# A change to a kernel

A Trainium2 kernel in raw Bass. Each change is traced through the code before it is run; then its result is given, and at the end why.

## The inputs

From the reference program:

~~~python
kernel_name = 'mk_hybrid_d1_jaxref_r8_9868c2'
~~~

The reference program's inputs, by name, type and shape:

~~~text
L0_attn_a_x: float32 [2, 1024, 128]
L0_attn_a_W_query: float32 [128, 128]
L0_attn_a_W_key: float32 [128, 128]
L0_attn_a_W_value: float32 [128, 128]
L0_attn_a_W_proj: float32 [128, 128]
L0_attn_a_b_proj: float32 [128]
L0_attn_b_in_proj_w: float32 [384, 128]
L0_attn_b_in_proj_b: float32 [384]
L0_attn_b_out_w: float32 [128, 128]
L0_attn_b_out_b: float32 [128]
L0_ffn_Wr: float32 [8, 128]
L0_ffn_br: float32 [8]
L0_ffn_Wl1: float32 [8, 128, 512]
L0_ffn_bl1: float32 [8, 512]
L0_ffn_Wl2: float32 [8, 256, 128]
L0_ffn_bl2: float32 [8, 128]
L0_ffn_biases_N: float32 [8]
~~~

## The kernel

This version passes the check below. Parts that the changes do not touch are left out, as marked.

~~~python
from contextlib import ExitStack
import concourse.bass as bass
from concourse import mybir
F32 = mybir.dt.float32
BF16 = mybir.dt.bfloat16
F32R = mybir.dt.float32r
ALU = mybir.AluOpType
ACT = mybir.ActivationFunctionType
AX = mybir.AxisListType
P = 128
BATCH, TOKENS, DIM = 2, 1024, 128
ROLL = 32
TILES = TOKENS // P
QUADS = BATCH * 2
QT = 4
QCOLS = QT * P
EPS = 1e-5
A_HEADS, A_DIM = 16, 8
GROUP = 4
GROUPS = A_HEADS // GROUP
UNITS = BATCH * GROUPS
PARTS = 3
PAIR_ROWS = PARTS * PARTS * A_DIM
MAX_ROWS_FROM = PAIR_ROWS + PARTS
SCORE_ROWS = MAX_ROWS_FROM + PARTS
VCOLS = A_DIM + 1
A_SCALE = float(A_DIM) ** -0.5
EXPERTS, HID = 8, 256
B_HEADS, B_DIM, WIN = 8, 16, 64
B_PAIRS = B_HEADS // 2
B_VCOLS = B_DIM + 1
WINS_PER_QUAD = QCOLS // WIN
B_SCALE = float(B_DIM) ** -0.5
NEG_BIG = -1e30
NEG_HUGE = -3e38
STEPS = []
# ... lines 37 to 40 left out
N_STEPS = len(STEPS)
DIAG = [s for s, (c, j, q, w) in enumerate(STEPS) if q == P * j]
LAST_STEP = [3, N_STEPS - 1]
ROUNDS = []
# ... lines 45 to 48 left out
N_ROUNDS = len(ROUNDS)
HALF_ROUNDS = QT * GROUP
RING = 3
PV_AFTER = 3
AHEAD = 3
def stage_plan():
# ... lines 55 to 58 left out
    def rounds_until(goal):
        nonlocal r, done1
        while r < N_ROUNDS and done1 < goal:
            plan.append(("S1", r))
            done1 += ROUNDS[r][3]
            r += 1
    for s in range(N_STEPS):
        for h in range(GROUP):
# ... lines 67 to 78 left out
            rounds_until(done2 * work)
        if not maxed and r >= HALF_ROUNDS + RING and s >= 7:
            plan.append(("MAX_NEXT", 0))
            maxed = True
# ... lines 83 to 85 left out
PLAN = stage_plan()
EARLY = {4: "NORM", 12: "TURN", 16: "ROUTER", 24: "ROUTER_EXP", 38: "WEIGHTS"}
ITEMS = [(n, f) for n in range(EXPERTS) for f in range(2)]
TURN_AT = 6
X_LOW_AT = 7
ROUTE_AT = 8
ROUTE_EXP_AT = 9
WEIGHTS_AT = 14
DOWN_LAG = 3
FINISH_AT = (1, 3, 5, 7)
Y_COPY_AT = DOWN_LAG + 1
Y_TURN_AT = DOWN_LAG + 2
Y_ADD_AT = Y_TURN_AT + 1
K_ACT, K_DVE = range(0, 4), range(4, 8)
FIRST_QK_AT, FIRST_K_AT, FIRST_V_AT = 8, 9, 14
SECOND_NORM_AT = 8
def b_plan():
    plan = []
    pairs = QUADS * QT
    for t in range(pairs + 5):
# ... lines 106 to 115 left out
        if c < QUADS:
            plan += [[("NORM", 2 * QUADS + c), ("STEPS", (2 if c + 1 < QUADS else 3) * QUADS + (c + 1) % QUADS)],
                     [("QK", c), ("K_MASK", 2 * c)], [("K_MASK", 2 * c + 1)], [("V", c)]][j]
        plan += {12: [("NORM", 3 * QUADS), ("ROUTER", 0)],
                 14: [("ROUTER_EXP", 0)], 18: [("WEIGHTS", 0)]}.get(t, [])
    return plan
B_PLAN = b_plan()
class Chain:
    def __init__(self, eng, sem):
        self.eng, self.sem, self.n = eng, sem, 0
    def add(self, ins):
        self.n += 1
        return ins.then_inc(self.sem, 1)
    def settle(self):
        if self.n:
            self.eng.wait_ge(self.sem, self.n)
def build(nc, x, w_q, w_k, w_v, w_proj, b_proj, b_in_wt, b_in_b, b_in_b_t, b_out_wt, b_out_b,
          wr_t, br, wl1, bl1_t, wl2, bl2, biases, ident, ident_bf, causal, key_rows,
          head_mask, order, out):
    with ExitStack() as ctx:
        def sb(name, shape, dt=F32):
            return ctx.enter_context(nc.sbuf_tensor(name, shape, dt))
        def sem(name):
            return ctx.enter_context(nc.semaphore(name))
        q_dram = nc.dram_tensor("q_parts", [BATCH, 2, A_HEADS, 2 * PARTS - 1, A_DIM, QCOLS], BF16).ap()
        ew_dram = nc.dram_tensor("expert_weights", [2, EXPERTS, QCOLS], F32).ap()
        k_dram = nc.dram_tensor("k_parts", [BATCH, A_HEADS, PARTS, A_DIM, TOKENS], BF16).ap()
        xs = sb("x_rolled", [P, BATCH * TILES, DIM])
        xn = sb("x_normed", [P, QT, DIM])
        xn_t = sb("x_normed_t", [P, BATCH, TOKENS + ROLL])
        ident_s = sb("ident_s", [P, P])
        ident_b = sb("ident_b", [P, P], BF16)
# ... lines 148 to 154 left out
        rstd = sb("rstd", [P, QT])
        v_s = sb("v_ones", [P, BATCH * TILES, A_HEADS, VCOLS])
        neg_max = sb("neg_max", [P, 2, GROUP, TILES])
        max_joined = sb("max_joined", [P, GROUP, QT])
        max_rest = sb("max_rest", [P, GROUP, QT])
        max_parts = sb("max_parts", [P, PARTS, GROUP, QT], BF16)
        max_t = sb("max_t", [PARTS * GROUP * QT, P], BF16)
        ctx_s = sb("ctx_s", [P, QCOLS])
        ctx_rec = sb("ctx_rec", [P, QT, GROUP])
# ... lines 164 to 172 left out
        with ExitStack() as early:
            region = early.enter_context(nc.sbuf_tensor("stacked_q_k", [P, BATCH, A_HEADS * TOKENS], F32))
            probs = early.enter_context(nc.sbuf_tensor("probs", [P, 2, GROUP, QCOLS], F32))
            scratch_from = nc.sbuf_bytes_remaining
            scratch = early.enter_context(nc.sbuf_tensor("scratch", [P, 8, QCOLS], F32))
        region_b = region[:].rearrange("p b w -> p (b w)").bitcast(BF16)
        side = A_HEADS * TOKENS
        q_rows = [region_b[0:SCORE_ROWS, (2 * b) * side:(2 * b + 1) * side]
                  .rearrange("r (c h t) -> r c h t", c=2, h=A_HEADS) for b in range(BATCH)]
        k_rows = [region_b[0:SCORE_ROWS, (2 * b + 1) * side:(2 * b + 2) * side].rearrange("r (h t) -> r h t", h=A_HEADS)
                  for b in range(BATCH)]
        part_s = scratch[:, 0:6, :].rearrange("p a q -> p (a q)").bitcast(BF16)\
            .rearrange("p (s c n q) -> p s c n q", s=2, c=2, n=PARTS)
        rest_s = scratch[:, 6:8, :]
        before = nc.sbuf_bytes_remaining
# ... lines 188 to 202 left out
        xl = sb("xn_t_lo", [P, 2, QCOLS], F32R)
        assert before - nc.sbuf_bytes_remaining <= 4 * A_HEADS * TOKENS
        silu_s = sb("silu", [P, 2, QCOLS])[:]
        gated = sb("gated", [P, 2, QCOLS])[:]
# ... lines 207 to 224 left out
        ps = ctx.enter_context(nc.psum_tensor("ps", [P, 8, QCOLS], F32))
        MISC = 7
        s_x = [sem(f"x_loaded_{c}") for c in range(QUADS)]
        s_const = sem("constants_loaded")
        s_wa = sem("attn_a_weights_loaded")
        s_dve = sem("dve_own")
        s_act = sem("act_own")
        s_pool = sem("pool_own")
        s_var = sem("variance_ready")
        s_std = sem("rstd_ready")
        s_normed = sem("quad_normed")
        s_norm_t = sem("quad_transposed")
        s_xt = sem("xn_t_written")
        s_xt_used = sem("xn_t_used")
        s_qk_psum = sem("qk_in_psum")
        s_part1 = sem("part1_ready")
        s_rest = sem("rest_ready")
        s_part2 = sem("part2_ready")
        s_part3 = sem("part3_ready")
        s_parts_out = sem("parts_stored")
        s_v_psum = sem("v_in_psum")
        s_v = sem("v_ready")
        s_ones = sem("v_ones_set")
        s_rows = [[sem(f"score_rows_loaded_{b}_{n}") for n in ("first", "rest")] for b in range(BATCH)]
        s_fixed = sem("fixed_rows_loaded")
        s_s1 = sem("round_scored")
        s_s1_read = sem("round_maxed")
        s_joined = sem("chunk_maxima_joined")
        s_maxp = sem("max_parts_ready")
        s_maxt = sem("max_transposed")
        s_maxc = sem("max_rows_copied")
        s_maxd = sem("max_rows_placed")
        s_s2 = sem("step_scored")
        s_probs = sem("exp_done")
        s_masked = sem("diagonal_masked")
        s_pv = sem("pv_done")
        s_ctx_clear = sem("ctx_bank_cleared")
        s_ctx_copied = sem("ctx_copied")
        s_ctx_t = sem("ctx_transposed")
        s_ctx_n = sem("ctx_normalised")
        s_ctxf_t = sem("ctx_tiles_transposed")
        s_ctxf = sem("ctx_t_written")
# ... lines 267 to 313 left out
        def rolled(dram, c):
            b, second = divmod(c, 2)
            full = QT - second
            t0, row = c * QT, ROLL + second * QCOLS
            yield xs[:, t0:t0 + full, :], dram[b, row:row + full * P, :].rearrange("(t p) d -> p t d", p=P)
            if second:
                row += full * P
                yield xs[0:P - ROLL, t0 + full, :], dram[b, row:TOKENS, :]
                yield xs[P - ROLL:P, t0 + full, :], dram[b, 0:ROLL, :]
        def quad_cols(c):
            return c // 2, ROLL + (c % 2) * QCOLS
        def y_bank(f):
            return 5 - f % 2
        def b_banks(c):
            return (MISC, 6) if c == 0 else (0, 1)
        def norm_bank(g):
            return 0 if g in (QUADS, 3 * QUADS) else MISC
        def norm_steps(dve, chain, g):
            c = g % QUADS
# ... lines 333 to 355 left out
        def norm_dve(dve, chain, g):
            for _ in norm_steps(dve, chain, g):
                pass
        def norm_pool(pool, g):
            pool.wait_ge(s_var, g + 1)
            if g:
                pool.wait_ge(s_normed, QT * g)
            nc.gpsimd.tensor_tensor(rstd[:], var_eps[:], minus_half[:], ALU.pow).then_inc(s_std, 1)
        def norm_pe(pe, g, bank=MISC):
            pe.wait_ge(s_normed, QT * (g + 1))
            for t in range(QT):
                ins = nc.tensor.transpose(ps[:, bank, t * P:(t + 1) * P], xn[:, t, :], ident_s[:])
            ins.then_inc(s_norm_t, 1)
        def norm_copy(act, g, r=None, bank=MISC):
            b, col = quad_cols(g % QUADS)
            act.wait_ge(s_norm_t, g + 1)
            if r is not None:
                if r >= 2:
                    act.wait_ge(s_up, 2 * len(ITEMS) * (r - 1))
                nc.scalar.copy(xh[:, r % 2, :], ps[:, bank, :]).then_inc(s_xh, 1)
            nc.scalar.copy(xn_t[:, b, col:col + QCOLS], ps[:, bank, :]).then_inc(s_xt, 1)
            if g < QUADS and g % 2:
                nc.scalar.copy(xn_t[:, b, 0:ROLL], ps[:, MISC, QCOLS - ROLL:QCOLS]).then_inc(s_xt, 1)
        PARTS_OUT = 2 * 16 * (3 * PARTS - 1)
        def xt_count(g):
            return g + 1 + (2 if g >= 3 else 1 if g >= 1 else 0)
        block = ctx.enter_context(nc.Block())
        def load_late(sp):
            sp.wait_ge(s_pv, N_STEPS * GROUPS)
            sp.dma_start(scratch[:], wl1.rearrange("n d h -> d n h")).then_inc(s_w1, 16)
            sp.dma_start(bl1_s, bl1_t).then_inc(s_w, 16)
            sp.dma_start(bl2_s[0:EXPERTS, :], bl2).then_inc(s_w, 16)
            sp.dma_start(wr_s, wr_t).then_inc(s_w, 16)
            sp.dma_start(br_s, br.partition_broadcast(P)).then_inc(s_w, 16)
            sp.dma_start(bias_s, biases.partition_broadcast(P)).then_inc(s_w, 16)
            sp.dma_start(order_s, order).then_inc(s_w, 16)
            sp.dma_start(b_win[:], b_in_wt).then_inc(s_w, 16)
            sp.dma_start(b_wout, b_out_wt).then_inc(s_w, 16)
            sp.dma_start(b_bin, b_in_b_t).then_inc(s_w, 16)
            sp.dma_start(b_bv, b_in_b[2 * DIM:3 * DIM].partition_broadcast(P)).then_inc(s_w, 16)
            sp.dma_start(b_bout, b_out_b.partition_broadcast(P)).then_inc(s_w, 16)
            sp.dma_start(mask_s, head_mask).then_inc(s_w, 16)
        def load_w2(sp):
            sp.wait_ge(s_wlo, 4)
            for f in range(2):
                sp.dma_start(scratch[:, 0:4, :].rearrange("p a (n f d) -> p (a n) f d", n=2, f=2)[:, :, f, :],
                             wl2[:, f * P:(f + 1) * P, :].rearrange("n h d -> h n d")).then_inc(s_w2, 16)
        W_PIECES = EXPERTS + EXPERTS // 2
        def w_piece(m):
            if m < EXPERTS:
                return scratch[:, m, :], w1_hi[:, m, :], w1_lo[:, m, :]
            e = slice(2 * (m - EXPERTS), 2 * (m - EXPERTS) + 2)
            raw = scratch[:, m - EXPERTS, :].rearrange("p (n f d) -> p n f d", n=2, f=2)
            return raw, w2_hi[:, e], w2_lo[:, e]
        def w_piece_at(u, sh):
            s, h = divmod(sh, GROUP)
            plain = [t for t in range(N_STEPS) if t not in DIAG]
            if u > GROUPS and h == GROUP - 1 and s in plain:
                m = (u - GROUPS - 1) * len(plain) + plain.index(s)
                return m if m < W_PIECES else None
            return None
        @block.sync
        def _(sp):
            def load_x(c):
                for dst, src in rolled(x, c):
                    sp.dma_start(dst, src).then_inc(s_x[c], 16)
            load_x(0)
            sp.dma_start(ident_s[:], ident).then_inc(s_const, 16)
            load_x(1)
            for n, w in enumerate((w_q, w_k, w_v, w_proj)):
                sp.dma_start(wa[:, n, :], w).then_inc(s_wa, 16)
            sp.dma_start(ident_b[:], ident_bf).then_inc(s_const, 16)
            sp.dma_start(causal_s[:], causal).then_inc(s_const, 16)
            sp.dma_start(bproj_s[:], b_proj.partition_broadcast(P)).then_inc(s_wa, 16)
            load_x(2)
            load_x(3)
            for b in range(BATCH):
                sp.dma_start(k_rows[b][PAIR_ROWS:SCORE_ROWS], key_rows).then_inc(s_fixed, 16)
                sp.dma_start(q_rows[b][PAIR_ROWS:MAX_ROWS_FROM].rearrange("r c h t -> r (c h t)"),
                             key_rows[PARTS:2 * PARTS].rearrange("r h t -> r (h t)")).then_inc(s_fixed, 16)
            def store_parts(b):
                for half in range(2):
                    cols = slice(half * QCOLS, (half + 1) * QCOLS)
                    sp.wait_ge(s_part3, 4 * b + 2 * half + 1)
                    for n in range(2 * PARTS - 1):
                        sp.dma_start(q_dram[b, half, :, n], part_s[:, 0, half, n % PARTS, :]).then_inc(s_parts_out, 16)
                    sp.wait_ge(s_part3, 4 * b + 2 * half + 2)
                    for n in range(PARTS):
                        sp.dma_start(k_dram[b, :, n, :, cols], part_s[:, 1, half, n, :]).then_inc(s_parts_out, 16)
            def load_rows(b):
                sp.wait_ge(s_parts_out, PARTS_OUT * (b + 1))
                for n, hs in enumerate((slice(0, GROUP), slice(GROUP, A_HEADS))):
                    for i in range(PARTS):
                        rows = slice(i * PARTS * A_DIM, (i + 1) * PARTS * A_DIM)
                        sp.dma_start(k_rows[b][rows, hs, :], k_dram[b].rearrange("h n d t -> (n d) h t")[:, hs, :])\
                            .then_inc(s_rows[b][n], 16)
                        for half in range(2):
                            sp.dma_start(q_rows[b][rows, half, hs, :],
                                         q_dram[b, half].rearrange("h n d t -> (n d) h t")
                                         [i * A_DIM:(i + PARTS) * A_DIM, hs, :]).then_inc(s_rows[b][n], 16)
            store_parts(0)
            load_rows(0)
            store_parts(1)
            for n in range(2 * UNITS):
                u, half = divmod(n, 2)
                b, hg = divmod(u, GROUPS)
                if n == 2:
                    load_rows(1)
                if n == 2 * (GROUPS + 1):
                    load_late(sp)
                if n == 2 * (GROUPS + 3):
                    load_w2(sp)
                sp.wait_ge(s_maxc, n + 1)
                sp.dma_start(q_rows[b][MAX_ROWS_FROM:SCORE_ROWS, half, hg * GROUP:(hg + 1) * GROUP, :]
                             .rearrange("r h (t q) -> r (h t) q", q=P), max_t[:]).then_inc(s_maxd, 16)
            for r in range(2 * QUADS):
                sp.wait_ge(s_ew_c, r + 1)
                sp.dma_start(ew_dram[r % 2], ew_t[:, r % 2, :]).then_inc(s_ew_dram, 16)
                if r == 0:
                    sp.wait_ge(s_wlo, W_PIECES)
                if r == 1:
                    sp.wait_ge(s_pv, N_STEPS * UNITS)
                if r >= 2:
                    sp.wait_ge(s_hid, len(ITEMS) * (r - 1))
                if r >= QUADS:
                    sp.wait_ge(s_bs, QT * min(r - 1, QUADS))
                sp.wait_ge(s_ew_dram, 16 * (r + 1))
                for n in range(EXPERTS // 2):
                    e = slice(2 * n, 2 * n + 2)
                    sp.dma_start(ew_wide[r % 2][:, e, :], ew_dram[r % 2, e].partition_broadcast(P))\
                        .then_inc(s_wide[r % 2][n], 16)
# ... lines 487 to 491 left out
        W_ALL = 16 * 12
        @block.gpsimd
        def _(pool):
# ... lines 495 to 498 left out
            norm_pool(pool, 1)
            nc.gpsimd.memset(v_s[:, :, :, A_DIM:VCOLS], 1.0).then_inc(s_ones, 1)
            for n in range(2 * QUADS):
                if n == QUADS:
                    norm_pool(pool, 2)
                    norm_pool(pool, 3)
                pool.wait_ge(s_part2, n + 1)
                p = part_s[:, n % 2, n // 2 % 2]
                nc.gpsimd.tensor_tensor(p[:, 2, :], rest_s[:, n % 2, :], p[:, 1, :], ALU.subtract).then_inc(s_part3, 1)
            def max_parts_of(u, half):
                n = 2 * u + half
                if half:
                    pool.wait_ge(s_joined, u + 1)
                else:
                    pool.wait_ge(s_s1_read, N_ROUNDS * u + HALF_ROUNDS)
                if n:
                    pool.wait_ge(s_maxt, n)
# ... lines 516 to 526 left out
            def mask_of(u, s):
                d = len(DIAG) * u + DIAG.index(s)
                pool.wait_ge(s_probs, GROUP * (N_STEPS * u + s + 1))
                tile = probs[:, s % 2, :, 0:P]
                nc.gpsimd.affine_select(out=tile, in_=tile, compare_op=ALU.is_ge, fill=0.0, base=0,
                                        pattern=[[0, GROUP], [1, P]], channel_multiplier=-1).then_inc(s_masked, 1)
# ... lines 533 to 547 left out
            def expert_items(f_index, items):
                for i in items:
                    k = len(ITEMS) * f_index + i
                    pool.wait_ge(s_gate, k + 1)
                    pool.wait_ge(s_wide[f_index % 2][i // 4], 16 * (f_index // 2 + 1))
                    if k >= 2:
                        pool.wait_ge(s_lo, k - 1)
                    nc.gpsimd.tensor_tensor(hidden[:, k % 2, :], gated[:, k % 2, :], ew_wide[f_index % 2][:, i // 2, :],
                                            ALU.mult).then_inc(s_hid, 1)
# ... lines 557 to 560 left out
            def b_constants():
                chain.add(nc.gpsimd.memset(b_vbd, 0.0))
                for e in range(2):
                    chain.settle()
                    chain.add(nc.gpsimd.memset(b_vbd[WIN * e:WIN * (e + 1), :, :, :, e * B_VCOLS + B_DIM], 1.0))
                chain.settle()
                chain.add(nc.gpsimd.tensor_scalar(mask_bias, mask_s, b_bin[:, 1:2], None, ALU.mult))
                chain.settle()
                nc.gpsimd.tensor_scalar(b_bout, b_bout, 2.0, None, ALU.mult).then_inc(s_bconst, 1)
                pool.wait_ge(s_bconst, 1)
            def moe(g0, r0):
                for c in range(QUADS):
# ... lines 573 to 575 left out
                    if c + 1 < QUADS or g0 == QUADS:
                        norm_pool(pool, g0 + c + 1)
                    last = c + 1 == QUADS and g0 == QUADS
                    some = SECOND_NORM_AT + 2 if last else len(ITEMS)
                    expert_items(r0 + c, range(2, some))
                    if last:
                        norm_pool(pool, g0 + c + 2)
                    expert_items(r0 + c, range(some, len(ITEMS)))
            moe(QUADS, 0)
            for kind, n in B_PLAN:
                if kind == "STEPS":
                    norm_pool(pool, n)
            moe(3 * QUADS, QUADS)
        @block.scalar
        def _(act):
            def parts_act(n):
                act.wait_ge(s_qk_psum, n + 1)
                if n >= 4:
                    act.wait_ge(s_parts_out, PARTS_OUT)
                p = part_s[:, n % 2, n // 2 % 2]
                nc.scalar.copy(p[:, 0, :], ps[:, n % 2, :]).then_inc(s_part1, 1)
            def parts_act2(n):
                act.wait_ge(s_rest, n + 1)
                nc.scalar.copy(part_s[:, n % 2, n // 2 % 2, 1, :], rest_s[:, n % 2, :]).then_inc(s_part2, 1)
            def v_act(c):
                act.wait_ge(s_v_psum, c + 1)
                nc.scalar.copy(v_s[:, c * QT:(c + 1) * QT, :, 0:A_DIM],
                               ps[:, 2 + c % 2, :].rearrange("p (t h d) -> p t h d", t=QT, h=A_HEADS)).then_inc(s_v, 1)
            for b in range(BATCH):
                for g in (2 * b, 2 * b + 1):
                    norm_copy(act, g)
                for k in range(2):
                    parts_act(4 * b + 2 * k)
                    parts_act(4 * b + 2 * k + 1)
                    parts_act2(4 * b + 2 * k)
                    parts_act2(4 * b + 2 * k + 1)
                    v_act(2 * b + k)
            def max_copy(u, half):
                n = 2 * u + half
                act.wait_ge(s_maxt, n + 1)
                if n:
                    act.wait_ge(s_maxd, 16 * n)
                nc.scalar.copy(max_t[:], max_bank(ps)).then_inc(s_maxc, 1)
            def exps(u, sh):
                s, h = divmod(sh, GROUP)
                c, j, q, w = STEPS[s]
                k = N_STEPS * u + s
                if k >= 2 and h == 0:
                    act.wait_ge(s_pv, k - 1)
                n = GROUP * k + h
                act.wait_ge(s_s2, n + 1)
                nc.scalar.activation(probs[:, s % 2, h, 0:w], ps[:, RING + n % RING, 0:w], ACT.Exp,
                                     scale=A_SCALE).then_inc(s_probs, 1)
            def ctx_copy(u, half):
                n = 2 * u + half
                act.wait_ge(s_pv, N_STEPS * u + LAST_STEP[half] + 1)
                if n:
                    act.wait_ge(s_ctx_t, n)
                nc.scalar.copy(ctx_s[:], ps[:, 6, :]).then_inc(s_ctx_copied, 1)
            def ctx_finish(b, halves=(0, 1)):
                for k in halves:
                    act.wait_ge(s_ctxf_t, 2 * b + k + 1)
                    if b and k == 0:
                        act.wait_ge(s_proj, 2)
                    bank = k if b == 0 else 6
                    nc.scalar.copy(ctx_t[:, k * QCOLS:(k + 1) * QCOLS], ps[:, bank, :]).then_inc(s_ctxf, 1)
                    if k == 0:
                        nc.scalar.copy(ctx_t[:, TOKENS:TOKENS + ROLL], ps[:, bank, 0:ROLL]).then_inc(s_ctxf, 1)
            def router_exp(g, r):
                act.wait_ge(s_rshift, r + 1)
                nc.scalar.activation(r_s[5], r_s[4], ACT.Exp).then_inc(s_rexp, 1)
            def ew_copy(r, bank=6):
                act.wait_ge(s_ew_t, r + 1)
                if r >= 2:
                    act.wait_ge(s_ew_dram, 16 * (r - 1))
                    act.wait_ge(s_down, len(ITEMS) * (r - 2) + 1)
                nc.scalar.copy(ew_t[0:EXPERTS, r % 2, :], ps[0:EXPERTS, bank, :]).then_inc(s_ew_c, 1)
            max_copy(0, 0)
            for u in range(UNITS):
                for kind, n in PLAN:
                    if kind == "S2":
                        exps(u, n)
                        m = w_piece_at(u, n)
                        if m is not None:
                            if m < EXPERTS:
                                act.wait_ge(s_w1, 16)
                            else:
                                act.wait_ge(s_w2, 32)
                            raw, hi, _ = w_piece(m)
                            nc.scalar.copy(hi, raw).then_inc(s_whi, 1)
                        early = EARLY.get(n) if u == UNITS - 1 else None
                        if early == "TURN":
                            norm_copy(act, QUADS, 0, 0)
# ... lines 669 to 680 left out
            def b_q_copy(c):
                act.wait_ge(s_bqk, 2 * c + 1)
                if c >= 2:
                    act.wait_ge(s_bs, QT * (c - 1))
                nc.scalar.activation(bq_s[:, c % 2, :], ps[:, b_banks(c)[0], :], ACT.Identity, bias=b_bin[:, 0:1])\
                    .then_inc(s_bq_c, 1)
            def b_k_copy(c):
                act.wait_ge(s_bqk, 2 * c + 2)
                if c:
                    act.wait_ge(s_bkd, len(K_DVE) * c)
                nc.scalar.activation(bk1_s, ps[:, b_banks(c)[1], :], ACT.Identity, bias=b_bin[:, 1:2]).then_inc(s_bk1, 1)
            def b_k_mask(c, heads):
                act.wait_ge(s_bconst, 1)
                if c < 2:
                    act.wait_ge(s_hid, len(ITEMS) * (QUADS - 1 + c))
                for h in heads:
                    nc.scalar.activation(bk_s[c % 2][:, h, :], ps[:, b_banks(c)[1], :], ACT.Identity,
                                         bias=mask_bias[:, h:h + 1], scale=mask_s[:, h:h + 1]).then_inc(s_bk_c, 1)
            def high(k):
                act.wait_ge(s_hid, k + 1)
                if k >= 3:
                    act.wait_ge(s_down, k - 2)
                nc.scalar.copy(hid_hi[:, k % 3, :], hidden[:, k % 2, :]).then_inc(s_hi, 1)
            def expert_items(f, pieces):
                for i, (n, half) in enumerate(ITEMS):
                    k = len(ITEMS) * f + i
                    if i == Y_COPY_AT and f % QUADS:
# ... lines 708 to 717 left out
            def y_copy(f):
                act.wait_ge(s_down, len(ITEMS) * (f + 1))
                if f:
                    act.wait_ge(s_y_t, f)
                nc.scalar.copy(y_s, ps[:, y_bank(f), :]).then_inc(s_y_c, 1)
# ... lines 723 to 742 left out
            def b_exp(p):
                act.wait_ge(s_bshift, p + 1)
                nc.scalar.activation(b_p[:, p % 3], b_p[:, p % 3], ACT.Exp, scale=B_SCALE).then_inc(s_bexp, 1)
            def b_pt_copy(p):
                act.wait_ge(s_bpt, p + 1)
                if p >= 2:
                    act.wait_ge(s_bo, p - 1)
                nc.scalar.copy(b_pt[:, p % 2], ps[:, 4, :].rearrange("p (g q) -> p g q", g=B_PAIRS)).then_inc(s_bpt_c, 1)
            def b_ot_copy(p):
                act.wait_ge(s_bot, p + 1)
                if p >= 2:
                    act.wait_ge(s_by, p - 1)
                nc.scalar.copy(b_ot[:, p % 2, :], ps[:, MISC, 0:P]).then_inc(s_bot_c, 1)
# ... lines 756 to 775 left out
        def _(dve):
            chain = Chain(dve, s_dve)
            nc.vector.memset(ps[:, 6, :], 0.0).then_inc(s_ctx_clear, 1)
            for b in range(BATCH):
                for g in (2 * b, 2 * b + 1):
                    norm_dve(dve, chain, g)
                for n in range(4 * b, 4 * b + 4):
                    dve.wait_ge(s_part1, n + 1)
                    if n >= 2:
                        dve.wait_ge(s_part3, n - 1)
                    nc.vector.tensor_tensor(rest_s[:, n % 2, :], ps[:, n % 2, :], part_s[:, n % 2, n // 2 % 2, 0, :],
                                            ALU.subtract).then_inc(s_rest, 1)
            def row_max(u, r):
                i, h, kc, w = ROUNDS[r]
                n = N_ROUNDS * u + r
                dve.wait_ge(s_s1, n + 1)
                if u and r == 0:
                    dve.wait_ge(s_maxp, 2 * u)
                nc.vector.tensor_reduce(neg_max[:, kc, h, i:i + 1], ps[:, n % RING, 0:w], AX.X, ALU.max,
                                        negate=True).then_inc(s_s1_read, 1)
                if r == N_ROUNDS - 1:
                    dve.wait_ge(s_s1_read, n + 1)
                    nc.vector.tensor_tensor(max_joined[:], neg_max[:, 0, :, QT:TILES], neg_max[:, 1, :, QT:TILES],
                                            ALU.min).then_inc(s_joined, 1)
            def ctx_norm(u, half):
# ... lines 801 to 812 left out
                nc.vector.tensor_tensor(dst.rearrange("p t (g d) -> p t g d", g=GROUP), v[:, :, :, 0:A_DIM],
                                        ctx_rec[:].unsqueeze(3).to_broadcast([P, QT, GROUP, A_DIM]),
                                        ALU.mult).then_inc(s_ctx_n, 1)
            def project(b, halves=(0, 1)):
                for k in halves:
                    c = 2 * b + k
                    dve.wait_ge(s_proj, c + 1)
                    x4 = xs[:, c * QT:(c + 1) * QT, :]
                    chain.settle()
                    nc.vector.tensor_tensor(x4, ps[:, k + 1 if b == 0 else 6, :].rearrange("p (t d) -> p t d", t=QT), x4, ALU.add)\
                        .then_inc(s_proj_read, 1)
                    dve.wait_ge(s_proj_read, c + 1)
                    chain.add(nc.vector.tensor_tensor(x4, x4, bproj_s[:].unsqueeze(1).to_broadcast([P, QT, DIM]), ALU.add))
            def x_low_steps(g, r):
                b, col = quad_cols(g % QUADS)
                dve.wait_ge(s_xt, xt_count(g))
                dve.wait_ge(s_xh, r + 1)
                if r >= 2:
                    dve.wait_ge(s_up, 2 * len(ITEMS) * (r - 1))
                nc.vector.tensor_tensor(xl[:, r % 2, :], xn_t[:, b, col:col + QCOLS], xh[:, r % 2, :].bitcast(F32),
                                        ALU.subtract).then_inc(s_xl, 1)
                yield
# ... lines 835 to 914 left out
            def route(g, r, bank=MISC):
                for _ in route_steps(g, r, bank):
                    pass
# ... lines 918 to 939 left out
            def low(k):
                dve.wait_ge(s_hi, k + 1)
                if k >= 3:
                    dve.wait_ge(s_down, k - 2)
                nc.vector.tensor_tensor(hid_lo[:, k % 3, :], hidden[:, k % 2, :], hid_hi[:, k % 3, :].bitcast(F32),
                                        ALU.subtract).then_inc(s_lo, 1)
            def b_v(c):
                dve.wait_ge(s_bconst, 1)
                for k in range(2):
# ... lines 949 to 951 left out
                    for e in range(2):
                        lanes = slice(WIN * e, WIN * (e + 1))
                        src = ps[lanes, b_banks(c)[k], :].rearrange("p (w g e d) -> p w g e d", w=4, g=B_PAIRS, e=2)[:, :, :, e, :]
                        bias = b_bv[lanes, :].rearrange("p (g e d) -> p g e d", g=B_PAIRS, e=2)[:, :, e, :]
# ... lines 956 to 958 left out
            def b_k_mask(c, heads):
                dve.wait_ge(s_bk1, c + 1)
                if c >= 2:
                    dve.wait_ge(s_bs, QT * (c - 1))
                else:
                    dve.wait_ge(s_hid, len(ITEMS) * (QUADS - 1 + c))
                for h in heads:
                    nc.vector.tensor_scalar(bk_s[c % 2][:, h, :], bk1_s, mask_s[:, h:h + 1], None, ALU.mult)\
                        .then_inc(s_bkd, 1)
            def expert_items(f, between):
                def take(i):
                    for steps, first, count in between:
                        if i >= first:
                            for _ in range(count):
                                if next(steps, "end") == "end":
                                    break
                for i, (n, half) in enumerate(ITEMS):
                    k = len(ITEMS) * f + i
                    dve.wait_ge(s_silu, k + 1)
# ... lines 978 to 998 left out
            def y_add(f):
                dve.wait_ge(s_y_t, f + 1)
                x4 = xs[:, (f % QUADS) * QT:(f % QUADS + 1) * QT, :]
                chain.settle()
                nc.vector.tensor_tensor(x4, ps[:, 6, :].rearrange("p (t d) -> p t d", t=QT), x4, ALU.add)\
                    .then_inc(s_added, 1)
                dve.wait_ge(s_added, f + 1 + (QUADS if f >= QUADS else 0))
            def moe(g0, r0):
                for c in range(QUADS):
# ... lines 1008 to 1020 left out
            def b_shift(p, take):
                dve.wait_ge(s_bs, p + 1)
                s = ps[:, 2 + p % 2, :].rearrange("p (h k) -> p h k", h=B_HEADS)
                if p >= 3:
                    dve.wait_ge(s_bpt, p - 2)
                chain.add(nc.vector.tensor_reduce(b_mx[:, p % 2], s, AX.X, ALU.max))
                max_at = chain.n
                take(2)
                dve.wait_ge(s_dve, max_at)
                nc.vector.tensor_tensor(b_p[:, p % 3], s, b_mx[:, p % 2].unsqueeze(2).to_broadcast([P, B_HEADS, WIN]),
                                        ALU.subtract).then_inc(s_bshift, 1)
# ... lines 1032 to 1044 left out
            def b_add(c):
                dve.wait_ge(s_by, QT * (c + 1))
                x4 = xs[:, c * QT:(c + 1) * QT, :]
                chain.settle()
                chain.add(nc.vector.scalar_tensor_tensor(out=x4, in0=ps[:, 5, :].rearrange("p (t d) -> p t d", t=QT),
                                                         scalar=2.0, in1=x4, op0=ALU.mult, op1=ALU.add))
                chain.settle()
                nc.vector.tensor_tensor(x4, x4, b_bout.unsqueeze(1).to_broadcast([P, QT, DIM]), ALU.add)\
                    .then_inc(s_added, 1)
                dve.wait_ge(s_added, QUADS + c + 1)
            steps = iter(())
            def take(count):
                for _ in range(count):
                    next(steps, None)
# ... lines 1059 to 1082 left out
        def _(pe):
            pe.wait_ge(s_const, 48)
            pe.wait_ge(s_wa, 80)
            pe.wait_ge(s_ctx_clear, 1)
            for b in range(BATCH):
                for g in (2 * b, 2 * b + 1):
                    if g:
# ... lines 1090 to 1092 left out
                for k in range(2):
                    cols = xn_t[:, b, k * QCOLS:(k + 1) * QCOLS]
                    for s in range(2):
                        n = 4 * b + 2 * k + s
                        if n >= 2:
                            pe.wait_ge(s_rest, n - 1)
                        nc.tensor.matmul(ps[:, n % 2, :], wa[:, s, :], cols, start=True, stop=True).then_inc(s_qk_psum, 1)
                    c = 2 * b + k
                    if c >= 2:
                        pe.wait_ge(s_v, c - 1)
                    for t in range(QT):
                        ins = nc.tensor.matmul(ps[:, 2 + c % 2, t * P:(t + 1) * P], cols[:, t * P:(t + 1) * P],
                                               wa[:, 2, :], start=True, stop=True)
                    ins.then_inc(s_v_psum, 1)
            pe.wait_ge(s_v, QUADS)
            pe.wait_ge(s_ones, 1)
            def score_queries(u, r):
                i, h, kc, w = ROUNDS[r]
                b, hg = divmod(u, GROUPS)
                n = N_ROUNDS * u + r
                if r == 0:
                    pe.wait_ge(s_rows[b][hg > 0], 16 * 9)
                    pe.wait_ge(s_fixed, 16 * 2 * BATCH)
                if n >= RING:
                    pe.wait_ge(s_s1_read, n - RING + 1)
                diagonal = kc == i // QT
                ins = nc.tensor.matmul(ps[:, n % RING, 0:w],
                                       q_rows[b][0:MAX_ROWS_FROM, i // QT, hg * GROUP + h, i % QT * P:(i % QT + 1) * P],
                                       k_rows[b][0:MAX_ROWS_FROM, hg * GROUP + h, kc * QCOLS:kc * QCOLS + w],
                                       start=True, stop=not diagonal)
                if diagonal:
                    ins = nc.tensor.matmul(ps[:, n % RING, w - P:w], ident_b[:], causal_s[:], start=False, stop=True)
                ins.then_inc(s_s1, 1)
            def turn_max(u, half):
                n = 2 * u + half
                pe.wait_ge(s_maxp, n + 1)
                if half == 0 and u:
                    pe.wait_ge(s_ctx_n, 2 * (u - 1) + 1)
                if half and u:
                    pe.wait_ge(s_ctx_n, 2 * u)
                if n:
                    pe.wait_ge(s_maxc, n)
                nc.tensor.transpose(max_bank(ps), max_parts[:].rearrange("p a h t -> p (a h t)"), ident_b[:])\
                    .then_inc(s_maxt, 1)
            def score_keys(u, sh):
                s, h = divmod(sh, GROUP)
                c, j, q, w = STEPS[s]
                b, hg = divmod(u, GROUPS)
                if sh == 0:
                    pe.wait_ge(s_maxd, 16 * (2 * u + 1))
# ... lines 1143 to 1145 left out
                if n >= RING:
                    pe.wait_ge(s_probs, n - RING + 1)
                nc.tensor.matmul(ps[:, RING + n % RING, 0:w], k_rows[b][:, hg * GROUP + h, j * P:(j + 1) * P],
                                 q_rows[b][:, c, hg * GROUP + h, q - c * QCOLS:q - c * QCOLS + w],
                                 start=True, stop=True).then_inc(s_s2, 1)
            def weigh_values(u, s):
                c, j, q, w = STEPS[s]
                b, hg = divmod(u, GROUPS)
                pe.wait_ge(s_probs, GROUP * (N_STEPS * u + s + 1))
                if s in DIAG:
# ... lines 1156 to 1158 left out
                for h in range(GROUP):
                    ins = nc.tensor.matmul(ps[32 * h:32 * h + VCOLS, 6, q - c * QCOLS:q - c * QCOLS + w],
                                           v_s[:, b * TILES + j, hg * GROUP + h, :], probs[:, s % 2, h, 0:w],
                                           start=(j == 0), stop=(j == 4 * c + 3))
                ins.then_inc(s_pv, 1)
            def turn_ctx(u, half):
                n = 2 * u + half
                pe.wait_ge(s_ctx_copied, n + 1)
                if n:
                    pe.wait_ge(s_ctx_n, n)
                if half == 0:
                    pe.wait_ge(s_maxc, 2 * u + 2)
                else:
                    pe.wait_ge(s_maxc, min(2 * u + 3, 2 * UNITS))
                for t in range(QT):
                    ins = nc.tensor.transpose(ps[:, MISC, t * P:(t + 1) * P], ctx_s[:, t * P:(t + 1) * P], ident_s[:])
                ins.then_inc(s_ctx_t, 1)
            def turn_context(b, k, bank):
                for t in range(QT):
                    ins = nc.tensor.transpose(ps[:, bank, t * P:(t + 1) * P], ctx_tok[:, k * QT + t, :], ident_s[:])
                ins.then_inc(s_ctxf_t, 1)
            def project_context(b, k, bank):
                for t in range(QT):
                    col = ROLL + (k * QT + t) * P
                    ins = nc.tensor.matmul(ps[:, bank, t * P:(t + 1) * P], ctx_t[:, col:col + P], wa[:, 3, :],
                                           start=True, stop=True)
                ins.then_inc(s_proj, 1)
            def finish_batch_0():
                pe.wait_ge(s_ctx_n, 2 * GROUPS)
                pe.wait_ge(s_s1_read, N_ROUNDS * (GROUPS + 1))
                for k in range(2):
                    turn_context(0, k, k)
                pe.wait_ge(s_ctxf, 3)
                for k in range(2):
                    project_context(0, k, k + 1)
                pe.wait_ge(s_proj_read, 2)
            def finish_batch_1(step):
# ... lines 1196 to 1198 left out
                if step < 2:
                    if step:
                        pe.wait_ge(s_ctxf, 3 + 2)
                    turn_context(1, k, 6)
                else:
                    if k == 0:
                        pe.wait_ge(s_ctxf, 3 + 3)
                    else:
                        pe.wait_ge(s_proj_read, 2 + 1)
                    project_context(1, k, 6)
            def router(g, r, bank=MISC):
                b, col = quad_cols(g % QUADS)
                pe.wait_ge(s_xt, xt_count(g))
                for t in range(QT):
                    ins = nc.tensor.matmul(ps[:, bank, t * EXPERTS:(t + 1) * EXPERTS],
                                           xn_t[:, b, col + t * P:col + (t + 1) * P], wr_s, start=True, stop=True)
                ins.then_inc(s_router, 1)
            def turn_weights(g, r, bank=6):
                pe.wait_ge(s_ew, r + 1)
                if r == 1:
                    pe.wait_ge(s_proj_read, 4)
                if r > QUADS or 2 <= r < QUADS:
                    pe.wait_ge(s_added, max(r - 1, QUADS) + QUADS if r >= QUADS else r - 1)
                for t in range(QT):
                    ins = nc.tensor.transpose(ps[0:EXPERTS, bank, t * P:(t + 1) * P], r_s[8][:, t, :], ident_s[:])
                ins.then_inc(s_ew_t, 1)
            for r in range(N_ROUNDS):
                score_queries(0, r)
                if r == HALF_ROUNDS + RING:
                    turn_max(0, 0)
            for u in range(UNITS):
                for kind, n in PLAN:
# ... lines 1231 to 1242 left out
                    if kind == "CTX_PREV" and u % GROUPS:
                        turn_ctx(u - 1, 1)
                    early = EARLY.get(n) if kind == "S2" and u == UNITS - 1 else None
                    if early == "TURN":
                        norm_pe(pe, QUADS, 0)
# ... lines 1248 to 1256 left out
            def products(dst, w_hi, w_lo, v_hi, v_lo, start, stop):
                nc.tensor.matmul(dst, w_lo, v_hi, start=start, stop=False)
                nc.tensor.matmul(dst, w_hi, v_lo, start=False, stop=False)
                return nc.tensor.matmul(dst, w_hi, v_hi, start=False, stop=stop)
            def expert_items(f, pieces):
                pe.wait_ge(s_ew_c, f + 1)
                pe.wait_ge(s_xl, f + 1)
                def down(k):
                    i = k % len(ITEMS)
                    n, half = ITEMS[i]
                    pe.wait_ge(s_lo, k + 1)
                    products(ps[:, y_bank(k // len(ITEMS)), :], w2_hi[:, n, half, :], w2_lo[:, n, half, :], hid_hi[:, k % 3, :],
                             hid_lo[:, k % 3, :], False, i == len(ITEMS) - 1).then_inc(s_down, 1)
                for i, (n, half) in enumerate(ITEMS):
                    k = len(ITEMS) * f + i
                    if k >= 2:
# ... lines 1273 to 1295 left out
            def b_qk(c):
                b, col = quad_cols(c)
                pe.wait_ge(s_xt, xt_count(2 * QUADS + c))
                if c >= 2:
                    pe.wait_ge(s_bv_c, 4 * c)
                if c == 0:
                    pe.wait_ge(s_added, QUADS - 1)
                for s in range(2):
                    nc.tensor.matmul(ps[:, b_banks(c)[s], :], b_win[:, s * DIM:(s + 1) * DIM],
                                     xn_t[:, b, col:col + QCOLS], start=True, stop=True).then_inc(s_bqk, 1)
# ... lines 1306 to 1320 left out
            def finish_y(f):
                pe.wait_ge(s_y_c, f + 1)
                if f == QUADS - 1:
                    pe.wait_ge(s_bv_c, 4)
                if f % QUADS < QUADS - 1:
                    pe.wait_ge(s_ew_c, f + 2)
                for t in range(QT):
                    ins = nc.tensor.transpose(ps[:, 6, t * P:(t + 1) * P], y_s[:, t * P:(t + 1) * P], ident_s[:])
                ins.then_inc(s_y_t, 1)
            def moe(g0, r0):
                for c in range(QUADS):
                    pieces = {}
                    if c + 1 < QUADS:
                        pieces = {TURN_AT: lambda c=c: norm_pe_after(pe, g0 + c + 1, r0 + c),
                                  ROUTE_AT - 1: lambda c=c: router(g0 + c + 1, r0 + c + 1),
                                  WEIGHTS_AT: lambda c=c: turn_weights(g0 + c + 1, r0 + c + 1)}
                    elif g0 == QUADS:
                        pieces = {TURN_AT: lambda c=c: norm_pe_after(pe, g0 + c + 1, r0 + c),
                                  FIRST_QK_AT: lambda: b_qk(0), FIRST_V_AT: lambda: b_v(0)}
                    expert_items(r0 + c, pieces)
            def norm_pe_after(pe, g, r):
                pe.wait_ge(s_ew_c, r + 1)
                norm_pe(pe, g)
# ... lines 1344 to 1359 left out
            def turn_probs(p):
                pe.wait_ge(s_bexp, p + 1)
                if p:
                    pe.wait_ge(s_bpt_c, p)
                for g2 in range(B_PAIRS):
                    ins = nc.tensor.transpose(ps[:, 4, g2 * P:(g2 + 1) * P],
                                              b_p[:, p % 3, 2 * g2:2 * g2 + 2, :].rearrange("p h k -> p (h k)"), ident_s[:])
                ins.then_inc(s_bpt, 1)
            def weigh(p):
                c, t = divmod(p, QT)
                pe.wait_ge(s_bpt_c, p + 1)
                pe.wait_ge(s_bv_c, 4 * c + 4)
                if p:
                    pe.wait_ge(s_bo_n, p)
                for g2 in range(B_PAIRS):
                    for e in range(2):
                        ins = nc.tensor.matmul(ps[WIN * e:WIN * (e + 1), 6, g2 * 2 * B_VCOLS:(g2 + 1) * 2 * B_VCOLS],
                                               b_pt[:, p % 2, g2, WIN * e:WIN * (e + 1)], b_vbd[:, c % 2, 2 * t + e, g2, :],
                                               start=True, stop=True)
                ins.then_inc(s_bo, 1)
            def turn_out(p, free):
                pe.wait_ge(s_bo_n, p + 1)
                if p:
                    pe.wait_ge(s_bot_c, p)
                pe.wait_ge(s_xt, free)
                nc.tensor.transpose(ps[:, MISC, 0:P], b_o[:, p % 2, :], ident_s[:]).then_inc(s_bot, 1)
            def out_proj(p):
                c, t = divmod(p, QT)
                pe.wait_ge(s_bot_c, p + 1)
                if t == 0:
                    pe.wait_ge(s_added, QUADS + c)
                nc.tensor.matmul(ps[:, 5, t * DIM:(t + 1) * DIM], b_ot[:, p % 2, :], b_wout,
                                 start=True, stop=True).then_inc(s_by, 1)
# ... lines 1393 to 1421 left out
def max_bank(ps):
    return ps[0:PARTS * GROUP * QT, 7, 0:P // 2].bitcast(BF16)
def constants():
    import numpy as np
    def bf(a):
        bits = np.ascontiguousarray(a, np.float32).view(np.uint32)
        return ((bits + 0x7FFF + ((bits >> 16) & 1)) >> 16).astype(np.uint16)
    def split(a):
        parts = []
        for _ in range(PARTS):
            parts.append(bf(a))
            a = a - (parts[-1].astype(np.uint32) << 16).view(np.float32)
        return np.stack(parts)
# ... lines 1435 to 1441 left out
    return {
        "ident": np.eye(P, dtype=np.float32), "ident_bf": bf(np.eye(P)), "causal": causal,
        "key_rows": key_rows, "head_mask": mask,
        "order": np.tile(np.arange(EXPERTS, 0, -1, dtype=np.float32), (P, 1)),
    }
def kernel(**inputs):
# ... lines 1448 to 1464 left out
    for name, v in arrays.items():
        v = np.ascontiguousarray(v)
        feed[f"in_{name}"] = v
        ap = nc.dram_tensor(f"in_{name}", v.shape, mybir.dt.from_np(v.dtype), kind="ExternalInput").ap()
        args[name] = ap.bitcast(BF16) if v.dtype == np.uint16 else ap
    out = nc.dram_tensor("out_x", (BATCH, TOKENS, DIM), F32, kind="ExternalOutput").ap()
# ... lines 1471 to 1474 left out
~~~

## The check

Each version is built for the chip and then run in the instruction-level simulator with its race detector on. The run must end, and the outputs must be finite and agree with the reference within bounds. A version can fail by a data race, a semaphore race, a deadlock, NaN or inf, wrong values, a read of memory that it has not written, or a refusal by the build. The simulator fills memory that was never written with NaN and refuses most reads of bytes that still belong to an earlier tile.

## Change 1, to the kernel above

~~~diff
--- before.py
+++ after.py
@@ -241,11 +241,11 @@
         s_rest = sem("rest_ready")
         s_part2 = sem("part2_ready")
         s_part3 = sem("part3_ready")
-        s_parts_out = sem("parts_stored")
+        s_parts_out = [sem(f"parts_stored_{n}") for n in range(2 * BATCH)]
         s_v_psum = sem("v_in_psum")
         s_v = sem("v_ready")
         s_ones = sem("v_ones_set")
-        s_rows = [[sem(f"score_rows_loaded_{b}_{n}") for n in ("first", "rest")] for b in range(BATCH)]
+        s_rows = [[sem(f"score_rows_loaded_{b}_{n}") for n in ("first_0", "first_1", "rest")] for b in range(BATCH)]
         s_fixed = sem("fixed_rows_loaded")
         s_s1 = sem("round_scored")
         s_s1_read = sem("round_maxed")
@@ -376,7 +376,7 @@
             nc.scalar.copy(xn_t[:, b, col:col + QCOLS], ps[:, bank, :]).then_inc(s_xt, 1)
             if g < QUADS and g % 2:
                 nc.scalar.copy(xn_t[:, b, 0:ROLL], ps[:, MISC, QCOLS - ROLL:QCOLS]).then_inc(s_xt, 1)
-        PARTS_OUT = 2 * 16 * (3 * PARTS - 1)
+        PARTS_OUT = 16 * (3 * PARTS - 1)
         def xt_count(g):
             return g + 1 + (2 if g >= 3 else 1 if g >= 1 else 0)
         block = ctx.enter_context(nc.Block())
@@ -433,34 +433,46 @@
                 sp.dma_start(k_rows[b][PAIR_ROWS:SCORE_ROWS], key_rows).then_inc(s_fixed, 16)
                 sp.dma_start(q_rows[b][PAIR_ROWS:MAX_ROWS_FROM].rearrange("r c h t -> r (c h t)"),
                              key_rows[PARTS:2 * PARTS].rearrange("r h t -> r (h t)")).then_inc(s_fixed, 16)
-            def store_parts(b):
-                for half in range(2):
-                    cols = slice(half * QCOLS, (half + 1) * QCOLS)
-                    sp.wait_ge(s_part3, 4 * b + 2 * half + 1)
-                    for n in range(2 * PARTS - 1):
-                        sp.dma_start(q_dram[b, half, :, n], part_s[:, 0, half, n % PARTS, :]).then_inc(s_parts_out, 16)
-                    sp.wait_ge(s_part3, 4 * b + 2 * half + 2)
-                    for n in range(PARTS):
-                        sp.dma_start(k_dram[b, :, n, :, cols], part_s[:, 1, half, n, :]).then_inc(s_parts_out, 16)
-            def load_rows(b):
-                sp.wait_ge(s_parts_out, PARTS_OUT * (b + 1))
-                for n, hs in enumerate((slice(0, GROUP), slice(GROUP, A_HEADS))):
-                    for i in range(PARTS):
-                        rows = slice(i * PARTS * A_DIM, (i + 1) * PARTS * A_DIM)
-                        sp.dma_start(k_rows[b][rows, hs, :], k_dram[b].rearrange("h n d t -> (n d) h t")[:, hs, :])\
-                            .then_inc(s_rows[b][n], 16)
-                        for half in range(2):
-                            sp.dma_start(q_rows[b][rows, half, hs, :],
-                                         q_dram[b, half].rearrange("h n d t -> (n d) h t")
-                                         [i * A_DIM:(i + PARTS) * A_DIM, hs, :]).then_inc(s_rows[b][n], 16)
-            store_parts(0)
-            load_rows(0)
-            store_parts(1)
+            def store_q(b, half):
+                sp.wait_ge(s_part3, 4 * b + 2 * half + 1)
+                for n in range(2 * PARTS - 1):
+                    sp.dma_start(q_dram[b, half, :, n], part_s[:, 0, half, n % PARTS, :])\
+                        .then_inc(s_parts_out[2 * b + half], 16)
+            def store_k(b, half):
+                sp.wait_ge(s_part3, 4 * b + 2 * half + 2)
+                for n in range(PARTS):
+                    sp.dma_start(k_dram[b, :, n, :, half * QCOLS:(half + 1) * QCOLS], part_s[:, 1, half, n, :])\
+                        .then_inc(s_parts_out[2 * b + half], 16)
+            def load_rows(b, hs, halves, loaded):
+                for half in halves:
+                    sp.wait_ge(s_parts_out[2 * b + half], PARTS_OUT)
+                cols = slice(halves[0] * QCOLS, (halves[-1] + 1) * QCOLS)
+                for i in range(PARTS):
+                    rows = slice(i * PARTS * A_DIM, (i + 1) * PARTS * A_DIM)
+                    sp.dma_start(k_rows[b][rows, hs, cols], k_dram[b].rearrange("h n d t -> (n d) h t")[:, hs, cols])\
+                        .then_inc(loaded, 16)
+                    for half in halves:
+                        sp.dma_start(q_rows[b][rows, half, hs, :],
+                                     q_dram[b, half].rearrange("h n d t -> (n d) h t")
+                                     [i * A_DIM:(i + PARTS) * A_DIM, hs, :]).then_inc(loaded, 16)
+            first, rest = slice(0, GROUP), slice(GROUP, A_HEADS)
+            store_q(0, 0)
+            store_k(0, 0)
+            store_q(0, 1)
+            load_rows(0, first, [0], s_rows[0][0])
+            store_k(0, 1)
+            load_rows(0, first, [1], s_rows[0][1])
+            load_rows(0, rest, [0, 1], s_rows[0][2])
+            for half in range(2):
+                store_q(1, half)
+                store_k(1, half)
             for n in range(2 * UNITS):
                 u, half = divmod(n, 2)
                 b, hg = divmod(u, GROUPS)
                 if n == 2:
-                    load_rows(1)
+                    for half in range(2):
+                        load_rows(1, first, [half], s_rows[1][half])
+                    load_rows(1, rest, [0, 1], s_rows[1][2])
                 if n == 2 * (GROUPS + 1):
                     load_late(sp)
                 if n == 2 * (GROUPS + 3):
@@ -591,7 +603,7 @@
             def parts_act(n):
                 act.wait_ge(s_qk_psum, n + 1)
                 if n >= 4:
-                    act.wait_ge(s_parts_out, PARTS_OUT)
+                    act.wait_ge(s_parts_out[n // 2 % 2], PARTS_OUT)
                 p = part_s[:, n % 2, n // 2 % 2]
                 nc.scalar.copy(p[:, 0, :], ps[:, n % 2, :]).then_inc(s_part1, 1)
             def parts_act2(n):
@@ -1111,8 +1123,13 @@
                 b, hg = divmod(u, GROUPS)
                 n = N_ROUNDS * u + r
                 if r == 0:
-                    pe.wait_ge(s_rows[b][hg > 0], 16 * 9)
+                    if hg:
+                        pe.wait_ge(s_rows[b][2], 16 * 9)
+                    else:
+                        pe.wait_ge(s_rows[b][0], 16 * 6)
                     pe.wait_ge(s_fixed, 16 * 2 * BATCH)
+                if r == HALF_ROUNDS and hg == 0:
+                    pe.wait_ge(s_rows[b][1], 16 * 6)
                 if n >= RING:
                     pe.wait_ge(s_s1_read, n - RING + 1)
                 diagonal = kc == i // QT
~~~

### Trace

1. Hunks in order.
   - Semaphores: `s_parts_out` becomes four semaphores indexed 2b+half. `s_rows[b]` becomes three: first_0, first_1, rest.
   - `PARTS_OUT` falls from 256 to 128.
   - Sync stores and loads: `store_parts` splits into `store_q` and `store_k`. `load_rows` takes `b, hs, halves, loaded`. These touch part_s, q_dram, k_dram, q_rows and k_rows.
   - Sync unit loop: at n == 2 a loop `for half in range(2)` issues the batch 1 loads.
   - Scalar `parts_act`: the wait moves to `s_parts_out[n // 2 % 2]`.
   - Tensor `score_queries`: r == 0 waits for 96 or 144. A new wait for 96 stands at r == HALF_ROUNDS.

2. Store counts. `store_q` issues 2·3−1 = 5 DMAs and `store_k` issues 3, so each semaphore ends at 16·8 = 128 = `PARTS_OUT`. The old total was 256 per batch, which is two of these. The Trainium skill's page on DMA says only the full increment means the data has landed. Waiting for 128 on a semaphore that never exceeds 128 demands all eight stores, so no other DMA can fill the count.

3. Load counts. With one half, each i issues one k load and one q load, giving 3·2 = 6 DMAs and 96. With both halves each i issues 1+2, giving 9 DMAs and 144. The tensor waits `16 * 6` and `16 * 9` are these totals.

4. Does the early load read DRAM that is still being stored? `load_rows(0, first, [0], ...)` waits on `s_parts_out[0]` for 128. It reads q_dram[0, 0] and k_dram[0] columns 0:512. The stores of batch 0 then in flight or still to come are q_dram[0, 1] and `store_k(0, 1)`, which writes columns 512:1024. These are disjoint. The half 1 load waits on `s_parts_out[1]`, whose 128 includes `store_k(0, 1)`, issued just before it. The rest load waits for both. No race here.

5. Does scalar overwrite part_s while a store reads it? For n = 4 and 5, n//2%2 = 0, so the target is half 0 and the wait is on `s_parts_out[0]`, covering the q and k stores of half 0. For n = 6 and 7 the target is half 1 and the wait is on `s_parts_out[1]`. Slots 1 and 2 are written later through s_part1, s_rest and s_part2. The wait at the head of `parts_act` closes this.

6. Could the sync queue block the others? Its first waits are s_part3 ≥ 1, 2, 3, then `s_parts_out[0]`, then s_part3 ≥ 4. The Pool loop producing s_part3 needs s_part2 from scalar for n < 4, and neither needs score rows. For n = 4..7 scalar waits on stores already issued. There is no cycle.

7. Does a query round read half 1 early? `max_parts_of` for half 0 waits for `N_ROUNDS * u + HALF_ROUNDS`, so the first 16 rounds are i = 0..3, four heads each. The join reads second key chunks only for `QT:TILES`, so these rounds use kc = 0. Operands are q half i//4 = 0 and k columns 0:w with w ≤ 512, all in first_0. Round 16 waits for first_1. For u = 4 the same holds with b = 1. For u = 1 the rest semaphore covers heads 4..15. The waits suffice.

8. The sync unit loop, by hand. Each trip begins with `u, half = divmod(n, 2)`.
   - n = 0: u = 0, half = 0. The max DMA writes `q_rows[0][MAX_ROWS_FROM:SCORE_ROWS, 0, 0:4, :]`.
   - n = 1: u = 0, half = 1, and half 1 of the same heads is written.
   - n = 2: u = 1, half = 0, b = 0, hg = 1. Then `for half in range(2): load_rows(1, first, [half], s_rows[1][half])` runs.

   Is `half` a separate name in that inner loop? Both loops stand in the same Python function body, so it is the same variable. After the inner loop half is 1. The `for half in halves` inside `load_rows` is local to that function and does no harm. The earlier `for half in range(2)` around the batch 1 stores is overwritten by divmod.

9. Consequence at n = 2. After `sp.wait_ge(s_maxc, n + 1)` the DMA is `q_rows[b][MAX_ROWS_FROM:SCORE_ROWS, half, hg * GROUP:(hg + 1) * GROUP, :]` with half = 1. The maxima of unit 1, half 0 therefore go to rows 75..77, half 1, heads 4..7. At n = 3 divmod gives half = 1 and the same bytes are written again with the correct maxima. At n = 4 half = 0 again but u = 2, so heads 8..11. No trip writes rows 75..77 of q_rows[0], half 0, heads 4..7.

10. Does another writer cover those bytes? The fixed DMA writes `q_rows[b][PAIR_ROWS:MAX_ROWS_FROM]`, rows 72..74. `load_rows` writes rows 0..71. The key_rows DMA to SCORE_ROWS goes to k_rows. Among the printed lines the max DMA is the only writer of rows 75..77 in q_rows.

11. Are they read? `score_keys(1, sh)` uses `q_rows[b][:, c, hg * GROUP + h, q - c * QCOLS:...]`, all 78 rows, with hg = 1. Its first half steps have c = 0. The wait at sh == 0 is s_maxd ≥ 16·3 = 48, which the misdirected DMA still satisfies, so nothing stalls. The matmul reads never-written SBUF, which the simulator holds as NaN. The lines left out of `score_keys` cannot supply the data, since the operand itself is printed.

12. Is the double write of half 1 a race? The n = 3 DMA follows s_maxc ≥ 4, and `max_copy` for n = 3 waits s_maxd ≥ 48, which includes the n = 2 DMA. They are ordered. The left-out part of `score_keys` may hold the wait for the second half; that does not alter step 11.

13. Five more semaphores are created against the 256 on the core, of which some are reserved. The printed declarations are below that, though part of the list is left out.

14. Weighing. The split of stores and loads is sound in counts and order. The certain fault is the clobbered `half` at n == 2. On every schedule, unit 1's first score step reads three rows of q_rows that were never written. The NaN would otherwise pass through the Exp into probs and the context, so NaN is the downstream face of the same fault. The forecast is a read of unwritten memory, met first in `score_keys(1, 0)`.

Verdict before the run: it reads memory that it has not written, or goes out of bounds (chance of passing: 3 in 100).

### Result

The version read memory that it had not written, or went out of bounds.

~~~text
RuntimeError: Attempt to read data for sbuf tensor stacked_q_k (id: 36) accessed memory that's partially uninitialized
~~~

## Trying a fix

Steps 8 to 11 of the trace found this fault. The tensor named in the message, `stacked_q_k`, holds `q_rows`; the partly uninitialized bytes are rows 75..77 of half 0, heads 4..7. A repair can leave `half` from `divmod(n, 2)` intact up to the DMA of `max_t`.

~~~diff
--- before.py
+++ after.py
@@ -471,6 +471,6 @@
                 b, hg = divmod(u, GROUPS)
                 if n == 2:
-                    for half in range(2):
-                        load_rows(1, first, [half], s_rows[1][half])
+                    for k in range(2):
+                        load_rows(1, first, [k], s_rows[1][k])
                     load_rows(1, rest, [0, 1], s_rows[1][2])
                 if n == 2 * (GROUPS + 1):
~~~

With the inner loop on `k`, `half` is 0 at n == 2, so the maxima of unit 1 land in half 0 of heads 4..7, and n == 3 fills half 1. The printed part of the sync function reads no `k` elsewhere. The counts 96, 144 and 128 match their DMAs. The remaining risk is that the first fault hid another, such as a race in the split loads or a line left out that still uses `s_parts_out` as one semaphore. Chance of passing: 88 in 100.

The patched version passed the check.

The pass confirms that keeping `half` intact cures the fault; the patched version was not run on a chip. It adds no wait and gives up no part of the change. The earlier `for half in range(2)` around the batch 1 stores needs no mending, since `divmod` rebinds the name before its next use. The try's worry about a left-out use of `s_parts_out` was a guess, and no failure of that kind showed. The hunks were run only together, so no single hunk is proven.

## Why change 1 failed

A Python `for` does not open a scope: its variable is a local of the enclosing function and keeps its last value. That rule of the language decides the case. Before the change, trip n = 2 called `load_rows(1)`, whose own `for half in range(2)` was local to that function.

A chip would be harmed (not run): rows 75 to 77 of half 0, heads 4 to 7, would hold leftover SBUF bytes instead of the maxima, and they enter the scores.

The trace in hindsight. The forecast was right. Steps 8 to 11 decided it and hold. Recounted, 96, 144, 128, rows 75 to 77 and `s_maxd` at 48 all hold.

Step 6 says too much where it has scalar wait for n = 4..7 on stores already issued: nothing makes those waits begin after the stores are issued, and `store_k(0, 1)` is issued only after sync has waited on `s_parts_out[0]` and `s_part3` for 4. Its conclusion stands, since these stores need only the parts of n < 4 and the stores before them.

Step 7 infers the key chunk of the first 16 rounds, because the lines that fill `ROUNDS` are left out. Step 11 likewise relies on the unseen `STEPS` for c = 0 in the first steps. The pass of the patched version, which keeps the split of stores and loads, supports steps 2 to 7 in the simulator only.

To carry over. When a `for` loop is added to a Python function, check whether its variable is already bound in that function and is read afterwards before it is bound again. Then follow each later use of the name, here a DMA destination index, for the trip on which the inner loop runs.
